# A change to a kernel

A Trainium2 kernel in raw Bass. Each change is traced through the code before it is run; then its result is given, and at the end why.

## The inputs

From the reference program:

~~~python
kernel_name = 'mk_cond_resid_d2_seqx_r2_c152d2'
~~~

The reference program's inputs, by name, type and shape:

~~~text
x: float32 [4, 1024, 1024]
fside_BxSx1_0: float32 [4, 1024, 1]
cond_2048: float32 [4, 1024]
L1_cond_W_emb: float32 [1024, 2048]
L1_cond_b_emb: float32 [2048]
L1_cond_g_norm: float32 [1024]
L1_cond_W_qkv: float32 [1024, 3072]
L1_cond_g_q: float32 [64]
L1_cond_g_k: float32 [64]
L1_cond_W_out: float32 [1024, 1024]
~~~

## The kernel

This version passes the check below. Parts that the changes do not touch are left out, as marked.

~~~python
from contextlib import ExitStack
import concourse.bass as bass
from concourse import mybir
F32 = mybir.dt.float32
F32R = mybir.dt.float32r
BF16 = mybir.dt.bfloat16
I32 = mybir.dt.int32
U8 = mybir.dt.uint8
ALU = mybir.AluOpType
ACT = mybir.ActivationFunctionType
AX = mybir.AxisListType.X
ADD_ALL = bass.bass_isa.ReduceOp.add
P = 128
LOWEST = -3.4028234663852886e38
SIGN = -2147483648
def wait(e, sem, value):
    if not isinstance(value, int) or value > 0:
        e.wait_ge(sem, value)
def wait_apart(e, sem, value, passed):
    e.wait_ge(sem, value)
    e.sem_inc(passed, 1)
def cond_block(nc, x, s_in, cond, w_emb, b_emb, g_norm, w_qkv, g_q, g_k, w_out, out, ctx):
    B, N, D = x.shape
    T = N // P
    KT = D // P
    DH = g_q.shape[0]
    HEADS = D // DH
    PAIRS = HEADS // 2
    TOPK = 10240
    STEPS = 32
    UNROLL = 8
    WARM = 12
    EPS = 1e-6
    HALF = N // 2
    CHUNK = T * N // 4
    NC = B * KT
    assert T == 8 and KT == 8 and PAIRS == 8 and HALF == 512 and DH == 64
    def sem(name):
        return ctx.enter_context(nc.semaphore(name))
    def sb(name, shape, dt=F32):
        return ctx.enter_context(nc.sbuf_tensor(name, shape, dt))
# ... lines 42 to 44 left out
    wemb_v = feat[:].rearrange("p k n -> p (k n)").rearrange("p (k n) -> p k n", k=KT)
    wq = sb("wq", [P, KT, 3, P])
    v2 = sb("v2", [P, 2, T, 2, DH + 1])
    pt = sb("pt", [P, 2, N])
    stage = sb("stage", [P, 4, P], F32R)
    sq = sb("sq", [P, 4, DH])
    qkn = sb("qkn", [P, 4, DH])
    otok = sb("otok", [P, T, P])
    trash = sb("trash", [P, 2, CHUNK], U8)
    gqk = sb("gqk", [P, 2, DH])
    identr = sb("identr", [P, P], F32R)
    ident = identr[:].bitcast(F32)
    heads_t = sb("heads_t", [DH + 1, N])
    tri = sb("tri", [P, P])
    mz = sb("mz", [P, 2, DH + T], F32R)
    mx2 = sb("mx2", [P, 2, T, 2])
    paramsT = sb("paramsT", [P, NC + 24])
    gain = sb("gain", [P, 2 * KT, B])
    s_sb = sb("s_sb", [P, B, T])
    small = {n: sb(n, [P, w]) for n, w in dict(
        ss=4, rs=4, half4=4, rl=T, kmx=T, knm=T, kz=T, krz=T, kw=T, cnt=8, tot4=4, tot=1, eq4=4, neq=1, reach=1,
        pre=1, r0=1, rank=1, carry=1, ssx=T, rsx=T).items()}
    ss, rs, half4, rl = (small[n] for n in ("ss", "rs", "half4", "rl"))
    kmx, knm, kz, krz, kw = (small[n] for n in ("kmx", "knm", "kz", "krz", "kw"))
    cnt, tot4, tot, eq4, neq, reach, pre, r0, rank, carry, ssx, rsx = (
        small[n] for n in ("cnt", "tot4", "tot", "eq4", "neq", "reach", "pre", "r0", "rank", "carry", "ssx", "rsx"))
    state = sb("state", [P, 3], I32)
# ... lines 72 to 75 left out
    thr_f = thr.bitcast(F32)
    inner = ExitStack()
    sB0 = inner.enter_context(nc.sbuf_tensor("sB0", [P, 4, N], F32R))
    sA0 = inner.enter_context(nc.sbuf_tensor("sA0", [P, 4, N], F32R))
    sB1 = inner.enter_context(nc.sbuf_tensor("sB1", [P, 4, N], F32R))
    sA1 = inner.enter_context(nc.sbuf_tensor("sA1", [P, 4, N], F32R))
# ... lines 82 to 95 left out
    pst = ctx.enter_context(nc.psum_tensor("pst", [P, 4, HALF], F32))
    ppv = ctx.enter_context(nc.psum_tensor("ppv", [P, 2, HALF], F32))
    pax = ctx.enter_context(nc.psum_tensor("pax", [P, 2, HALF], F32))
    paxr = pax[:].bitcast(F32R)
    d_par, d_wemb, d_gqk, d_s, d_tb, d_w, d_wo = (
        sem(n) for n in ("d_par", "d_wemb", "d_gqk", "d_s", "d_tb", "d_w", "d_wo"))
# ... lines 102 to 107 left out
        sem(n) for n in ("c_pool", "c_cst", "c_par", "c_parT", "c_cnd", "c_rows", "c_cndT"))
    k_max, k_key, k_exp, k_diag = sem("k_max"), sem("k_key"), sem("k_exp"), sem("k_diag")
    passed = sem("passed")
    y_mask, y_sum, y_up = sem("y_mask"), sem("y_sum"), sem("y_up")
    z_init, z_cnt, z_sum, z_up = sem("z_init"), sem("z_cnt"), sem("z_sum"), sem("z_up")
    f_dve, f_sum, f_tri, f_x1, f_sq, f_rs, f_xr, f_xt, f_ev = (
        sem(n) for n in ("f_dve", "f_sum", "f_tri", "f_x1", "f_sq", "f_rs", "f_xr", "f_xt", "f_ev"))
    a_qkv, a_sq, a_v, a_ss, a_rs, a_nm, a_tr, a_ev, a_row = (
        sem(n) for n in ("a_qkv", "a_sq", "a_v", "a_ss", "a_rs", "a_nm", "a_tr", "a_ev", "a_row"))
    m_s, m_mx, m_cb, m_row, m_ev = (sem(n) for n in ("m_s", "m_mx", "m_cb", "m_row", "m_ev"))
    t_st, t_ex, t_pv, t_mv, t_tk, t_rl, t_on, t_ot, t_oe = (
        sem(n) for n in ("t_st", "t_ex", "t_pv", "t_mv", "t_tk", "t_rl", "t_on", "t_ot", "t_oe"))
    o_wi, o_mm, o_add = sem("o_wi"), sem("o_mm"), sem("o_add")
    x_v = x.rearrange("b (p t) n -> b p t n", t=T)
    out_v = out.rearrange("b (p t) n -> b p t n", t=T)
    wqkv_v = w_qkv.rearrange("(k p) (s i c) -> p k s i c", p=P, s=3, i=PAIRS)
    def qkv_bank(alone, t):
        return ppv[:, 0, :] if alone and t % 2 else pax[:, 0, :]
    def max_banks(alone, j):
        return ppv if alone and (j + j // T) % 2 else pax
    CST = 2
    class Sync:
        def __init__(self, e):
            self.e = e
        def setup(self):
# ... lines 133 to 137 left out
            e.dma_start(params[NC + 16:NC + 24, :], g_norm.rearrange("(k p) -> k p", p=P)).then_inc(d_par, 16)
            e.dma_start(gqk[:, 0, :], g_q.partition_broadcast(P)).then_inc(d_gqk, 16)
            e.dma_start(gqk[:, 1, :], g_k.partition_broadcast(P)).then_inc(d_gqk, 16)
            e.dma_start(wemb_v, w_emb.rearrange("(k p) n -> p k n", p=P)).then_inc(d_wemb, 16)
            self.load_w(0)
        def load_keys(self, b):
            e = self.e
            for t in range(T):
                e.dma_start(keys[:, t, :], x_v[b, :, t, :]).then_inc(d_key[t], 16)
                if t == 0:
                    e.dma_start(tb[:], cond[b, :].partition_broadcast(P)).then_inc(d_tb, 16)
        def load_w(self, i):
            for s in range(3):
                self.e.dma_start(wq[:, :, s, :], wqkv_v[:, :, s, i, :]).then_inc(d_w, 16)
        def search_alone(self, b):
            pass
        def x_tile(self, b, t):
            self.e.dma_start(xin[:, t % 2, :], x_v[b, :, t, :]).then_inc(d_xin[t % 2], 16)
        def finalise_tile(self, b, t):
            e = self.e
            e.wait_ge(f_x1, T * b + t + 1)
            e.dma_start(out_v[b, :, t, :], xin[:, t % 2, :]).then_inc(d_x1[t % 2], 16)
            if t + 2 < T:
                e.wait_ge(d_x1[t % 2], 16 * (T // 2 * b + t // 2 + 1))
                e.wait_ge(f_xr, T * b + t + 1)
                self.x_tile(b, t + 2)
# ... lines 164 to 184 left out
        def residual(self, b, t, c):
            self.e.dma_start(xres[:, c * HALF:(c + 1) * HALF],
                             out_v[b, :, t, c * HALF:(c + 1) * HALF]).then_inc(d_res[c], 16)
        def prep_alone(self, b, kb):
            e = self.e
            if kb is not None:
                e.wait_ge(f_xr, T * (b + 1))
                self.load_keys(kb)
            e.wait_ge(a_qkv, T * (PAIRS * b + 1))
            self.load_w(1)
        def pair(self, b, i, par, search, prep, first):
            e, gp = self.e, PAIRS * b + i
            if prep:
                wait_apart(e, a_qkv, T * (gp + 2), passed)
                self.load_w((i + 2) % PAIRS)
            else:
                e.wait_ge(t_pv, CST + 2 * T * gp)
                e.dma_start(wo[:], w_out.rearrange("(k p) n -> p k n", p=P)).then_inc(d_wo, 16)
        def finish(self):
            for c in range(2):
                self.e.wait_ge(d_y[c], 16 * T * B)
                self.e.wait_ge(d_x1[c], 16 * T // 2 * B)
    class Pool:
        def __init__(self, e):
            self.e = e
        def setup(self):
            e = self.e
            e.memset(scn[:, P:2 * P], 0.0).then_inc(c_pool, 1)
            e.memset(tri[:], 1.0).then_inc(c_pool, 1)
            e.memset(half4[:], -0.5).then_inc(c_pool, 1)
            e.wait_ge(c_pool, 3)
            e.affine_select(out=identr[:], in_=scn[:, P:2 * P], compare_op=ALU.not_equal, fill=1.0, base=0,
                            pattern=[[-1, P]], channel_multiplier=1).then_inc(c_pool, 1)
            e.affine_select(out=tri[:], in_=tri[:], compare_op=ALU.is_gt, fill=0.0, base=0,
                            pattern=[[1, P]], channel_multiplier=-1).then_inc(c_pool, 1)
            e.memset(v2[:, :, :, :, DH:DH + 1], 1.0).then_inc(c_pool, 1)
            e.memset(ones, 1.0).then_inc(c_pool, 1)
            for t in range(T):
                self.keys_tile(0, t)
        def keys_tile(self, b, t):
            e, k = self.e, T * b + t
            wait_apart(e, k_key, 3 * k + 3, passed)
            e.affine_select(out=keys[:, t, :], in_=keys[:, t, :], compare_op=ALU.not_equal, fill=LOWEST,
                            base=t, pattern=[[-1, N]], channel_multiplier=T).then_inc(k_diag, 1)
            wait_apart(e, k_diag, k + 1, passed)
        def search_alone(self, b):
            pass
        def search_sum(self, z):
            e = self.e
            wait_apart(e, z_cnt, CST + 4 * z + 4, passed)
            e.partition_all_reduce(tot4[:], cnt[:, 0:4], P, ADD_ALL).then_inc(z_sum, 1)
        def boundary(self, ob, fb):
            e = self.e
            if fb is None:
                return
            wait_apart(e, f_dve, F_STEPS * fb + 4, passed)
            e.partition_all_reduce(eq4[:], cnt[:, 4:8], P, ADD_ALL).then_inc(f_sum, 1)
            for t in range(T):
                n = T * fb + t
                wait_apart(e, f_sq, n + 1, passed)
                e.tensor_scalar(rsx[:, t:t + 1], ssx[:, t:t + 1], 1.0 / D, EPS, ALU.mult, ALU.add).then_inc(f_rs, 1)
                e.wait_ge(f_rs, 2 * n + 1)
                e.tensor_tensor(rsx[:, t:t + 1], rsx[:, t:t + 1], half4[:, 0:1], ALU.pow).then_inc(f_rs, 1)
        def prep_tile(self, gp, t):
            e, u = self.e, T * gp + t
            wait_apart(e, a_ss, u + 1, passed)
            e.tensor_scalar(rs[:], ss[:], 1.0 / DH, EPS, ALU.mult, ALU.add).then_inc(a_rs, 1)
            e.wait_ge(a_rs, 2 * u + 1)
            e.tensor_tensor(rs[:], rs[:], half4[:], ALU.pow).then_inc(a_rs, 1)
        def prep_rows(self, gp, par):
            e = self.e
            wait_apart(e, a_qkv, T * gp + 1, passed)
            e.memset(sA[par][DH:DH + 1, 0:2, :].bitcast(F32), 0.0).then_inc(a_row, 1)
            e.memset(sA[par][DH:DH + 1, 2:4, :].bitcast(F32), -1.0).then_inc(a_row, 1)
            wait_apart(e, a_row, 2 * (gp + 1), passed)
        def prep_alone(self, b, kb):
            gp = PAIRS * b
            for t in range(T):
                self.prep_tile(gp, t)
                if t == 0:
                    wait_apart(self.e, a_rs, 2 * T * gp + 2, passed)
                    self.prep_rows(gp, 0)
                if kb is not None and t > 0:
                    self.keys_tile(kb, t - 1)
            if kb is not None:
                self.keys_tile(kb, T - 1)
        def pair(self, b, i, par, search, prep, first):
            e, gp = self.e, PAIRS * b + i
            if prep:
                self.prep_rows(gp + 1, 1 - par)
            else:
                wait_apart(e, d_wo, 16 * (b + 1), passed)
                for k in range(KT):
                    cols = slice(k * P, (k + 1) * P)
                    w = e.tensor_tensor(wo[:, k, cols], wo[:, k, cols], ident, ALU.add)
                w.then_inc(o_wi, 1)
            for t in range(T):
                last = prep and t == T - 1
                if search and t % 2 == 1 and not last:
                    self.search_sum(STEPS * b + 4 * i + t // 2)
                if prep:
                    self.prep_tile(gp + 1, t)
                if search and last:
                    z = STEPS * b + 4 * i + t // 2
                    self.search_sum(z)
                    wait_apart(e, z_sum, z + 1, passed)
        def finish(self):
            pass
    class Scalar:
        def __init__(self, e):
            self.e = e
        def setup(self):
            e = self.e
            for t in range(T):
                self.keys_tile(0, t)
            e.wait_ge(c_pool, 3)
            e.activation(carry[:], half4[:, 0:1], ACT.Copy).then_inc(t_ex, CST)
            e.wait_ge(c_par, 1)
            e.activation(paramsT[:], pax[:, 0, 0:NC + 24], ACT.Copy).then_inc(c_parT, 1)
        def keys_tile(self, b, t):
            e, k = self.e, T * b + t
            e.wait_ge(k_max, 2 * k + 2)
            e.activation(keys[:, t, :], keys[:, t, :], ACT.Exp, bias=knm[:, t:t + 1],
                         accum_out=kz[:, t:t + 1]).then_inc(k_exp, 1)
        def search_alone(self, b):
            pass
        def boundary(self, ob, fb):
# ... lines 312 to 315 left out
            if fb is not None:
                for g in range(2):
# ... lines 318 to 326 left out
                    if ob is None and g == 0:
                        e.wait_ge(c_cnd, 1)
                        e.activation(cond_rows.rearrange("b a n -> b (a n)"),
                                     pst[0:B, :, :].rearrange("b a n -> b (a n)"), ACT.Copy).then_inc(c_rows, 1)
                        e.wait_ge(c_cndT, 2)
                    for k in range(KT):
                        wait_apart(e, f_xt, 2 * KT * fb + KT * g + k + 1, passed)
                        e.activation(xnT[:, k, g * HALF:(g + 1) * HALF], ppv[:, k % 2, :], ACT.Identity,
                                     scale=gain[:, k, bass.ds(fb, 1)],
                                     bias=gain[:, KT + k, bass.ds(fb, 1)]).then_inc(f_ev, 1)
            if ob is not None:
                for c in range(2):
                    e.wait_ge(d_y[c], 16 * T * (ob + 1))
        def prep_tile(self, gp, par, t, alone=False):
            e, u = self.e, T * gp + t
            bank = qkv_bank(alone, t)
            e.wait_ge(a_qkv, u + 1)
            wait(e, a_nm, 3 * u)
            e.activation(qkn[:].rearrange("p h d -> p (h d)"), bank[:, 0:4 * DH], ACT.Copy)
            e.activation(sq[:].rearrange("p h d -> p (h d)"), bank[:, 0:4 * DH], ACT.Square).then_inc(a_sq, 1)
            e.activation(v2[:, par, t, :, 0:DH], bank[:, 4 * DH:6 * DH].rearrange("p (h d) -> p h d", h=2),
                         ACT.Copy).then_inc(a_v, 1)
        def stack_tile(self, gp, par, t):
            e, u = self.e, T * gp + t
            e.wait_ge(a_tr, u + 1)
            src = pax[:, 1, :].rearrange("p (h c) -> p h c", h=4)
            cols = slice(t * P, (t + 1) * P)
            e.activation(sB[par][:, :, cols], src, ACT.Copy)
            e.activation(sA[par][0:DH, 2:4, cols], src[DH:P, 2:4, :], ACT.Copy)
            e.activation(sA[par][0:DH, 0:2, cols], src[0:DH, 0:2, :], ACT.Copy).then_inc(a_ev, 1)
        def max_row(self, gp, par, hh):
            e = self.e
            e.wait_ge(m_row, 2 * gp + hh + 1)
            e.activation(sA[par][DH:DH + 1, hh, :], pax[DH:DH + 1, :, :].rearrange("p a b -> p (a b)"),
                         ACT.Copy).then_inc(m_ev, 1)
        def exp(self, gp, hh, kt):
            e, w = self.e, T * (2 * gp + hh) + kt
            e.wait_ge(t_st, w + 1)
            e.wait_ge(t_pv, CST + w - 1)
            e.activation(pt[:, kt % 2, :], pst[:, 2 * (kt % 2):2 * (kt % 2) + 2, :].rearrange("p a b -> p (a b)"),
                         ACT.Exp, scale=DH ** -0.5).then_inc(t_ex, 1)
        def out_move(self, gp, hh):
            e, g = self.e, 2 * gp + hh
            e.wait_ge(t_pv, CST + T * (g + 1))
            e.activation(heads_t[:], ppv[0:DH + 1, :, :].rearrange("p a b -> p (a b)"), ACT.Copy).then_inc(t_mv, 1)
        def out_rows(self, gp, i, h):
            e = self.e
            wait_apart(e, t_ot, 2 * gp + h + 1, passed)
            e.activation(oT[:, i, h * HALF:(h + 1) * HALF], pax[:, 1, :], ACT.Copy).then_inc(t_oe, 1)
        def prep_alone(self, b, kb):
            gp = PAIRS * b
            for t in range(T):
                self.prep_tile(gp, 0, t, True)
                if kb is not None:
                    self.keys_tile(kb, t)
                if t > 0:
                    self.stack_tile(gp, 0, t - 1)
            self.stack_tile(gp, 0, T - 1)
            self.max_row(gp, 0, 0)
        def pair(self, b, i, par, search, prep, first):
            gp = PAIRS * b + i
            self.exp(gp, 0, 0)
            self.max_row(gp, par, 1)
            for t in range(T):
                if t < T - 1:
                    self.exp(gp, 0, t + 1)
                else:
                    self.exp(gp, 1, 0)
                    self.out_move(gp, 0)
                if t == 0 and not first:
                    self.out_rows(gp - 1, i - 1, 0)
                if prep:
                    self.prep_tile(gp + 1, 1 - par, t)
                    if t > 0:
                        self.stack_tile(gp + 1, 1 - par, t - 1)
                if t == 0 and not first:
                    self.out_rows(gp - 1, i - 1, 1)
            for t in range(T):
                if t < T - 1:
                    self.exp(gp, 1, t + 1)
                if prep and t == 1:
                    self.stack_tile(gp + 1, 1 - par, T - 1)
                if prep and t == T // 2:
                    self.max_row(gp + 1, 1 - par, 0)
            self.out_move(gp, 1)
        def finish(self):
            pass
    class Vector:
        def __init__(self, e):
            self.e = e
        def setup(self):
            e = self.e
            e.memset(mz[:].bitcast(F32), 0.0).then_inc(c_cst, 1)
            e.memset(cnt[:], 0.0).then_inc(z_cnt, CST)
            e.memset(kz[:], 0.0).then_inc(t_on, CST)
            for t in range(T):
                self.keys_first(0, t)
# ... lines 424 to 436 left out
        def keys_first(self, b, t):
            e, k, c = self.e, T * b + t, slice(t, t + 1)
            e.wait_ge(d_key[t], 16 * (b + 1))
            e.tensor_reduce(kmx[:, c], keys[:, t, :], axis=AX, op=ALU.max).then_inc(k_max, 1)
            e.wait_ge(k_max, 2 * k + 1)
            e.tensor_scalar(knm[:, c], kmx[:, c], -1.0, None, ALU.mult).then_inc(k_max, 1)
        def keys_last(self, b, t):
            e, k, c = self.e, T * b + t, slice(t, t + 1)
            e.wait_ge(k_exp, k + 1)
            e.reciprocal(krz[:, c], kz[:, c]).then_inc(k_key, 1)
            e.wait_ge(d_s, 16)
            e.wait_ge(k_key, 3 * k + 1)
            e.scalar_tensor_tensor(kw[:, c], krz[:, c], 1.0 / N ** 0.5, s_sb[:, bass.ds(b, 1), t],
                                   ALU.mult, ALU.mult).then_inc(k_key, 1)
            e.wait_ge(d_tb, 16 * (b + 1))
            e.wait_ge(k_key, 3 * k + 2)
            e.scalar_tensor_tensor(keys[:, t, :], tb[:], kw[:, c], keys[:, t, :], ALU.mult, ALU.mult).then_inc(k_key, 1)
        def search_init(self, b):
            e = self.e
            e.wait_ge(k_diag, T * (b + 1))
            e.memset(prefix, 0)
            e.memset(reach[:], float(N * N))
            e.memset(bit[:], SIGN)
            e.memset(cand, SIGN)
            e.memset(thr, 0).then_inc(z_init, 1)
            e.wait_ge(z_init, b + 1)
        def search_count(self, z, c):
            e = self.e
            kv = keys[:].rearrange("p t n -> p (t n)")[:, c * CHUNK:(c + 1) * CHUNK]
            e.wait_ge(z_cnt, CST + 4 * z + c - 1)
            e.tensor_scalar(trash[:, c % 2, :], kv, thr_f, None, ALU.is_ge, ALU.add,
                            accum_out=cnt[:, c:c + 1]).then_inc(z_cnt, 1)
        def search_update(self, z):
            e, n = self.e, 6 * z
            e.wait_ge(z_sum, z + 1)
            e.tensor_reduce(tot[:], tot4[:], axis=AX, op=ALU.add).then_inc(z_up, 1)
            e.wait_ge(z_up, n + 1)
            e.tensor_scalar(acc[:], tot[:], TOPK - 0.5, None, ALU.is_ge).then_inc(z_up, 1)
            e.wait_ge(z_up, n + 2)
            e.tensor_scalar(bit[:], bit[:], 1, None, ALU.logical_shift_right)
            e.copy_predicated(reach[:], acc[:], tot[:])
            e.copy_predicated(prefix, acc[:], cand).then_inc(z_up, 1)
            e.wait_ge(z_up, n + 3)
            e.tensor_tensor(cand, prefix, bit[:], ALU.bitwise_or).then_inc(z_up, 1)
            e.wait_ge(z_up, n + 4)
            e.tensor_scalar(flip[:], cand, 31, -1, ALU.arith_shift_right, ALU.bitwise_xor).then_inc(z_up, 1)
            e.wait_ge(z_up, n + 5)
            e.scalar_tensor_tensor(thr, flip[:], SIGN, cand, ALU.bitwise_or, ALU.bitwise_xor).then_inc(z_up, 1)
            wait_apart(e, z_up, n + 6, passed)
        def search_alone(self, b):
            e = self.e
# ... lines 488 to 490 left out
            with e.Fori(0, STEPS // UNROLL) as q:
                for r in range(UNROLL):
# ... lines 493 to 510 left out
                    e.wait_ge(y_sum, z + 1)
                    e.tensor_reduce(tot[:], pst[:, 0, :], axis=AX, op=ALU.add).then_inc(y_up, 1)
                    e.wait_ge(y_up, n + 5)
                    e.tensor_scalar(acc[:], tot[:], TOPK - 0.5, None, ALU.is_ge).then_inc(y_up, 1)
                    wait_apart(e, y_up, n + 6, passed)
                    e.copy_predicated(reach[:], acc[:], tot[:])
                    e.copy_predicated(state[:], acc[:].broadcast_to([P, 3]), ahead[:, 1, :]).then_inc(y_up, 1)
                    wait_apart(e, y_up, n + 7, passed)
        def boundary(self, ob, fb):
            e = self.e
            if fb is not None:
                n = F_STEPS * fb
                kv = keys[:].rearrange("p t n -> p (t n)")
                for c in range(4):
                    if c > 1:
                        e.wait_ge(f_dve, n + c - 1)
                    e.tensor_scalar(trash[:, c % 2, :], kv[:, c * CHUNK:(c + 1) * CHUNK], thr_f, None, ALU.is_equal,
                                    ALU.add, accum_out=cnt[:, 4 + c:5 + c]).then_inc(f_dve, 1)
                e.wait_ge(f_sum, fb + 1)
                e.tensor_reduce(neq[:], eq4[:], axis=AX, op=ALU.add).then_inc(f_dve, 1)
                e.wait_ge(f_tri, fb + 1)
                e.tensor_reduce(pre[:], ppv[:, 0, 0:4], axis=AX, op=ALU.add).then_inc(f_dve, 1)
                e.wait_ge(f_dve, n + 6)
                e.scalar_tensor_tensor(r0[:], pre[:], neq[:], reach[:], ALU.subtract, ALU.add).then_inc(f_dve, 1)
                e.wait_ge(f_dve, n + 7)
                e.tensor_scalar(rank[:], r0[:], -1.0, float(TOPK), ALU.mult, ALU.add).then_inc(f_dve, 1)
                e.wait_ge(f_dve, n + 8)
            for t in range(T):
                if fb is not None:
# ... lines 540 to 547 left out
        def finalise_tile(self, b, t):
# ... lines 549 to 555 left out
            e.wait_ge(f_dve, n + 2)
            e.tensor_tensor_scan(scn[:], eqm[:], eqm[:], carry[:], ALU.add, ALU.max).then_inc(f_dve, 1)
            e.wait_ge(f_dve, n + 3)
            e.scalar_tensor_tensor(eqm[:], scn[:], rank[:], eqm[:], ALU.is_le, ALU.mult).then_inc(f_dve, 1)
            e.wait_ge(d_xin[t % 2], 16 * (T // 2 * b + t // 2 + 1))
            e.scalar_tensor_tensor(xin[:, t % 2, :], keys[:, t, :], thr_f, xin[:, t % 2, :],
                                   ALU.is_gt, ALU.add).then_inc(f_x1m, 1)
            e.wait_ge(f_dve, n + 4)
            e.wait_ge(f_x1m, T * b + t + 1)
            e.tensor_tensor(xin[:, t % 2, :], xin[:, t % 2, :], eqm[:], ALU.add).then_inc(f_x1, 1)
        def project_tile(self, b, t):
            e = self.e
            for c in range(2):
# ... lines 569 to 572 left out
                    e.wait_ge(d_y[c], 16 * (T * b + t))
                cols = slice(c * HALF, (c + 1) * HALF)
                e.tensor_tensor(yout[:, cols], pst[:, (2 * t + c) % 4, :], xres[:, cols], ALU.add).then_inc(o_add, 1)
        def prep_sums(self, gp, t):
            e, u = self.e, T * gp + t
            e.wait_ge(a_sq, u + 1)
            e.tensor_reduce(ss[:], sq[:], axis=AX, op=ALU.add).then_inc(a_ss, 1)
        def prep_split(self, gp, t):
            e, u = self.e, T * gp + t
            e.wait_ge(a_rs, 2 * u + 2)
            for h in range(4):
                i = e.scalar_tensor_tensor(qkn[:, h, :], qkn[:, h, :], rs[:, h:h + 1],
                                           gqk[:, h // 2, :], ALU.mult, ALU.mult)
            i.then_inc(a_nm, 1)
            wait(e, a_tr, u)
            e.wait_ge(a_nm, 3 * u + 1)
            st = stage[:]
            e.tensor_copy(st[:, 0:2, 0:DH], qkn[:, 0:2, :])
            e.tensor_copy(st[:, 2:4, DH:P], qkn[:, 2:4, :]).then_inc(a_nm, 1)
            e.wait_ge(a_nm, 3 * u + 2)
            e.tensor_tensor(st[:, 0:2, DH:P], qkn[:, 0:2, :], st[:, 0:2, 0:DH].bitcast(F32), ALU.subtract)
            e.tensor_tensor(st[:, 2:4, 0:DH], qkn[:, 2:4, :], st[:, 2:4, DH:P].bitcast(F32),
                            ALU.subtract).then_inc(a_nm, 1)
        def row_max(self, gp, j, alone=False):
            e, v = self.e, 4 * T * gp + 2 * j
            for c in range(2):
                e.wait_ge(m_s, v + c + 1)
                e.tensor_reduce(mx2[:, j // T, j % T, c:c + 1], max_banks(alone, j)[:, c, :], axis=AX,
                                op=ALU.max).then_inc(m_mx, 1)
            if j % T == T - 1:
                e.wait_ge(m_mx, v + 2)
                e.tensor_reduce(mz[:, j // T, DH:DH + T], mx2[:, j // T, :, :], axis=AX, op=ALU.max).then_inc(m_cb, 1)
        def normalise(self, gp, hh):
            e, g = self.e, 2 * gp + hh
            e.wait_ge(t_tk, g + 1)
            ov = ppv[:, :, 0:4 * (DH + 1)].rearrange("p a (q d) -> p a q d", q=4)
            rv = rl[:].rearrange("p (a q) -> p a q", a=2)
            e.reciprocal(rv, ov[:, :, :, DH]).then_inc(t_rl, 1)
            e.wait_ge(t_rl, g + 1)
            for a in range(2):
                i = e.tensor_tensor(otok[:, 4 * a:4 * a + 4, hh * DH:(hh + 1) * DH], ov[:, a, :, 0:DH],
                                    rv[:, a, :].unsqueeze(2).broadcast_to([P, 4, DH]), ALU.mult)
            i.then_inc(t_on, 1)
        def prep_alone(self, b, kb):
            gp = PAIRS * b
            for t in range(T):
                if kb is not None:
                    self.keys_first(kb, t)
                self.prep_sums(gp, t)
                if kb is not None and t > 0:
                    self.keys_last(kb, t - 1)
                self.prep_split(gp, t)
            if kb is not None:
                self.keys_last(kb, T - 1)
            for j in range(2 * T):
                self.row_max(gp, j, True)
        def pair(self, b, i, par, search, prep, first):
            gp = PAIRS * b + i
            if search and first:
                self.search_init(b + 1)
            for t in range(T):
                z = STEPS * b + 4 * i + t // 2
                last = prep and t == T - 1
                if search:
                    self.search_count(z, 2 * (t % 2))
                if not prep and t in (T // 2 - 1, T - 1):
                    self.normalise(gp, t // (T // 2))
                if search:
                    if t % 2 == 1 and not last:
                        self.search_count(z, 3)
                if prep:
                    self.prep_sums(gp + 1, t)
                if search and t % 2 == 0:
                    self.search_count(z, 1)
                elif search and not last:
                    self.search_update(z)
                if prep and t == T - 1:
                    self.normalise(gp, 0)
                if prep:
                    self.prep_split(gp + 1, t)
            if prep:
                for j in range(2 * T):
                    self.row_max(gp + 1, j)
                self.normalise(gp, 1)
            if search and prep:
                self.search_count(z, 3)
                self.search_update(z)
        def finish(self):
            pass
    class Tensor:
        def __init__(self, e):
            self.e = e
        def setup(self):
            e = self.e
            e.wait_ge(d_par, 48)
            e.wait_ge(c_pool, 4)
            e.transpose(pax[:, 0, 0:NC + 24], params, ident[0:NC + 24, 0:NC + 24]).then_inc(c_par, 1)
            e.wait_ge(c_parT, 1)
            e.wait_ge(c_cst, 1)
            e.matmul(ppv[:, 1, 0:P], ident, ident, start=True, stop=True).then_inc(t_pv, CST)
        def search_alone(self, b):
            e = self.e
# ... lines 675 to 721 left out
        def before(self, b):
            e = self.e
            e.wait_ge(f_dve, F_STEPS * b + 4)
            e.matmul(ppv[:, 0, 0:4], tri[:], cnt[:, 4:8], start=True, stop=True).then_inc(f_tri, 1)
# ... lines 726 to 743 left out
        def prep_tile(self, gp, t, alone=False):
            e, u = self.e, T * gp + t
            if t == 0:
                e.wait_ge(d_w, 48 * (gp + 1))
            elif t > 1 or not alone:
                e.wait_ge(a_v, u - 1 if alone else u)
            for k in range(KT):
                i = e.matmul(qkv_bank(alone, t)[:, 0:6 * DH], xnT[:, k, t * P:(t + 1) * P],
                             wq[:, k, :, :].rearrange("p s c -> p (s c)"), start=(k == 0), stop=(k == KT - 1))
            i.then_inc(a_qkv, 1)
        def transpose_tile(self, gp, t):
            e, u = self.e, T * gp + t
            e.wait_ge(a_nm, 3 * u + 3)
            if t > 0:
                e.wait_ge(a_ev, u)
            for h in range(4):
                i = e.transpose(paxr[:, 1, h * P:(h + 1) * P], stage[:, h, :], identr[:])
            i.then_inc(a_tr, 1)
        def score_max(self, gp, par, j, alone=False):
            e, v = self.e, 4 * T * gp + 2 * j
            if j == 0:
                e.wait_ge(a_ev, T * (gp + 1))
                e.wait_ge(a_row, 2 * (gp + 1))
            elif j == T + alone:
                e.wait_ge(m_ev, 2 * gp + 1)
            hh, qt = j // T, j % T
            for c in range(2):
                if j == T and alone or j % T and not alone:
                    e.wait_ge(m_mx, v + c - 1)
                elif alone and j > 1 and j != T + 1:
                    e.wait_ge(m_mx, v + c - 3)
                e.matmul(max_banks(alone, j)[:, c, :], sA[par][0:DH + 1, hh, qt * P:(qt + 1) * P],
                         sA[par][0:DH + 1, 2 + hh, c * HALF:(c + 1) * HALF], start=True, stop=True).then_inc(m_s, 1)
        def max_row(self, gp, hh):
            e = self.e
            e.wait_ge(m_cb, 2 * gp + hh + 1)
            for q in range(T):
                i = e.matmul(pax[0:DH + 1, q // 4, (q % 4) * P:(q % 4 + 1) * P], mz[:, hh, q:q + DH + 1],
                             identr[:], start=True, stop=True)
            i.then_inc(m_row, 1)
        def scores(self, gp, par, hh, kt):
            e, w = self.e, T * (2 * gp + hh) + kt
            if kt == 0:
                e.wait_ge(m_ev, 2 * gp + hh + 1)
            e.wait_ge(t_ex, CST + w - 1)
            for m, (op, k) in enumerate(((sA[par], DH + 1), (sB[par], P))):
                for c in range(2):
                    i = e.matmul(pst[:, 2 * (kt % 2) + c, :], op[0:k, 2 + hh, kt * P:(kt + 1) * P],
                                 op[0:k, hh, c * HALF:(c + 1) * HALF], start=(m == 0), stop=(m == 1),
                                 skip_group_check=True)
            i.then_inc(t_st, 1)
        def values(self, gp, par, hh, kt, between=None):
            e, w = self.e, T * (2 * gp + hh) + kt
            if kt == 0:
                e.wait_ge(t_on, CST + 2 * gp + hh)
            e.wait_ge(t_ex, CST + w + 1)
            for c in range(2):
                i = e.matmul(ppv[0:DH + 1, c, :], v2[:, par, kt, hh, :], pt[:, kt % 2, c * HALF:(c + 1) * HALF],
                             start=(kt == 0), stop=(kt == T - 1))
                if c == 0 and between is not None:
                    between()
            i.then_inc(t_pv, 1)
        def out_tokens(self, gp, hh):
            e, g = self.e, 2 * gp + hh
            e.wait_ge(t_mv, g + 1)
            for q in range(T):
                c = (q % 4) * (DH + 1)
                i = e.transpose(ppv[:, q // 4, c:c + DH + 1], heads_t[:, q * P:(q + 1) * P],
                                ident[0:DH + 1, 0:DH + 1])
            i.then_inc(t_tk, 1)
        def out_rows(self, gp, h):
            e = self.e
            if h == 0:
                e.wait_ge(t_on, CST + 2 * gp + 2)
            else:
                e.wait_ge(t_oe, 2 * gp + 1)
            for t in range(4):
                i = e.transpose(pax[:, 1, t * P:(t + 1) * P], otok[:, 4 * h + t, :], ident)
            i.then_inc(t_ot, 1)
        def prep_alone(self, b, kb):
            e, gp = self.e, PAIRS * b
            wait(e, t_oe, 2 * gp)
            e.wait_ge(f_ev, 2 * KT * (b + 1))
            if isinstance(gp, int) and gp == 0:
                e.wait_ge(c_cndT, 2)
                e.wait_ge(d_gqk, 32)
            for t in range(T):
                self.prep_tile(gp, t, True)
                if t > 0:
                    self.transpose_tile(gp, t - 1)
            self.transpose_tile(gp, T - 1)
            for j in range(2 * T):
                self.score_max(gp, 0, j, True)
                if j == T:
                    self.max_row(gp, 0)
        def pair(self, b, i, par, search, prep, first):
            e, gp = self.e, PAIRS * b + i
            self.scores(gp, par, 0, 0)
            if not first:
                self.out_tokens(gp - 1, 1)
            self.max_row(gp, 1)
            for t in range(T):
                if t < T - 1:
                    self.scores(gp, par, 0, t + 1)
                else:
                    self.scores(gp, par, 1, 0)
                self.values(gp, par, 0, t)
                if t == 0:
                    e.wait_ge(m_ev, 2 * gp + 2)
                    if not first:
                        self.out_rows(gp - 1, 0)
                if prep:
                    self.prep_tile(gp + 1, t)
                if t == 0 and not first:
                    self.out_rows(gp - 1, 1)
                if prep and t > 0:
                    if t == 1 and not first:
                        e.wait_ge(t_oe, 2 * gp)
                    self.transpose_tile(gp + 1, t - 1)
            gaps = ["row" if n == 9 else (n if n < 8 else n - 2 if n > 9 else None)
                    for n in range(3 * T - 6)] if prep else [None] * (3 * T - 6)
            def fill():
                what = gaps.pop(0)
                if what == "row":
                    self.max_row(gp + 1, 0)
                elif what is not None:
                    self.score_max(gp + 1, 1 - par, what)
            self.out_tokens(gp, 0)
            self.scores(gp, par, 1, 1)
            self.scores(gp, par, 1, 2)
            self.values(gp, par, 1, 0)
            if prep:
                self.transpose_tile(gp + 1, T - 1)
            self.values(gp, par, 1, 1)
            fill()
            for t in range(2, T):
                if t < T - 1:
                    self.scores(gp, par, 1, t + 1)
                    fill()
                self.values(gp, par, 1, t, fill)
                fill()
        def finish(self):
            pass
    F_STEPS = 8 + 4 * T
    f_x1m = sem("f_x1m")
    def batch(s, b, search, fb, kb):
        s.pair(b, 0, 0, search, True, True)
        with s.e.Fori(0, (PAIRS - 2) // 2) as ii:
            s.pair(b, 2 * ii + 1, 1, search, True, False)
            s.pair(b, 2 * ii + 2, 0, search, True, False)
        s.pair(b, PAIRS - 1, 1, search, False, False)
        s.boundary(b, fb)
        if fb is not None:
            s.prep_alone(fb, kb)
# ... lines 898 to 911 left out
        def _(e):
            program(Sync(e))
        @block.gpsimd
        def _(e):
            program(Pool(e))
        @block.scalar
        def _(e):
            program(Scalar(e))
        @block.vector
        def _(e):
            program(Vector(e))
        @block.tensor
        def _(e):
            program(Tensor(e))
NAMES = ["x", "fside_BxSx1_0", "cond_2048", "L1_cond_W_emb", "L1_cond_b_emb", "L1_cond_g_norm",
         "L1_cond_W_qkv", "L1_cond_g_q", "L1_cond_g_k", "L1_cond_W_out"]
def kernel(**inputs):
# ... lines 929 to 933 left out
    for name in NAMES:
        a = np.ascontiguousarray(inputs[name])
        arrays[f"in_{name}"] = a
        args.append(nc.dram_tensor(f"in_{name}", a.shape, mybir.dt.from_np(a.dtype), kind="ExternalInput").ap())
    args.append(nc.dram_tensor("out_x", arrays["in_x"].shape, F32, kind="ExternalOutput").ap())
# ... lines 939 to 943 left out
~~~

## The check

Each version is built for the chip and then run in the instruction-level simulator with its race detector on. The run must end, and the outputs must be finite and agree with the reference within bounds. A version can fail by a data race, a semaphore race, a deadlock, NaN or inf, wrong values, a read of memory that it has not written, or a refusal by the build. The simulator fills memory that was never written with NaN and refuses most reads of bytes that still belong to an earlier tile.

## Change 1, to the kernel above

~~~diff
--- before.py
+++ after.py
@@ -48,10 +48,11 @@
     pt = sb("pt", [P, 2, N])
     stage = sb("stage", [P, 4, P], F32R)
     sq = sb("sq", [P, 4, DH])
-    qkn = sb("qkn", [P, 4, DH])
+    qkn = sb("qkn", [P, 2, 4, DH])
     otok = sb("otok", [P, T, P])
-    trash = sb("trash", [P, 2, CHUNK], U8)
+    trash = sb("trash", [P, CHUNK], U8)
     gqk = sb("gqk", [P, 2, DH])
+    gain_qk = sb("gain_qk", [P, DH])
     identr = sb("identr", [P, P], F32R)
     ident = identr[:].bitcast(F32)
     heads_t = sb("heads_t", [DH + 1, N])
@@ -62,7 +63,7 @@
     gain = sb("gain", [P, 2 * KT, B])
     s_sb = sb("s_sb", [P, B, T])
     small = {n: sb(n, [P, w]) for n, w in dict(
-        ss=4, rs=4, half4=4, rl=T, kmx=T, knm=T, kz=T, krz=T, kw=T, cnt=8, tot4=4, tot=1, eq4=4, neq=1, reach=1,
+        ss=8, rs=8, half4=4, rl=T, kmx=T, knm=T, kz=T, krz=T, kw=T, cnt=8, tot4=4, tot=1, eq4=4, neq=1, reach=1,
         pre=1, r0=1, rank=1, carry=1, ssx=T, rsx=T).items()}
     ss, rs, half4, rl = (small[n] for n in ("ss", "rs", "half4", "rl"))
     kmx, knm, kz, krz, kw = (small[n] for n in ("kmx", "knm", "kz", "krz", "kw"))
@@ -112,8 +113,8 @@
     z_init, z_cnt, z_sum, z_up = sem("z_init"), sem("z_cnt"), sem("z_sum"), sem("z_up")
     f_dve, f_sum, f_tri, f_x1, f_sq, f_rs, f_xr, f_xt, f_ev = (
         sem(n) for n in ("f_dve", "f_sum", "f_tri", "f_x1", "f_sq", "f_rs", "f_xr", "f_xt", "f_ev"))
-    a_qkv, a_sq, a_v, a_ss, a_rs, a_nm, a_tr, a_ev, a_row = (
-        sem(n) for n in ("a_qkv", "a_sq", "a_v", "a_ss", "a_rs", "a_nm", "a_tr", "a_ev", "a_row"))
+    a_qkv, a_sq, a_v, a_ss, a_rs, a_hi, a_lo, a_tr, a_ev, a_row, a_g, a_qk = (
+        sem(n) for n in ("a_qkv", "a_sq", "a_v", "a_ss", "a_rs", "a_hi", "a_lo", "a_tr", "a_ev", "a_row", "a_g", "a_qk"))
     m_s, m_mx, m_cb, m_row, m_ev = (sem(n) for n in ("m_s", "m_mx", "m_cb", "m_row", "m_ev"))
     t_st, t_ex, t_pv, t_mv, t_tk, t_rl, t_on, t_ot, t_oe = (
         sem(n) for n in ("t_st", "t_ex", "t_pv", "t_mv", "t_tk", "t_rl", "t_on", "t_ot", "t_oe"))
@@ -219,6 +220,9 @@
                             pattern=[[1, P]], channel_multiplier=-1).then_inc(c_pool, 1)
             e.memset(v2[:, :, :, :, DH:DH + 1], 1.0).then_inc(c_pool, 1)
             e.memset(ones, 1.0).then_inc(c_pool, 1)
+            e.wait_ge(d_gqk, 32)
+            e.tensor_tensor(gain_qk[:], gqk[:, 0, :], gqk[:, 1, :], ALU.mult).then_inc(a_g, 1)
+            e.wait_ge(a_g, 1)
             for t in range(T):
                 self.keys_tile(0, t)
         def keys_tile(self, b, t):
@@ -247,13 +251,27 @@
                 e.tensor_tensor(rsx[:, t:t + 1], rsx[:, t:t + 1], half4[:, 0:1], ALU.pow).then_inc(f_rs, 1)
         def prep_tile(self, gp, t):
             e, u = self.e, T * gp + t
+            cols = slice(4 * (t % 2), 4 * (t % 2) + 4)
+            st, qk = stage, qkn[:, t % 2]
             wait_apart(e, a_ss, u + 1, passed)
-            e.tensor_scalar(rs[:], ss[:], 1.0 / DH, EPS, ALU.mult, ALU.add).then_inc(a_rs, 1)
-            e.wait_ge(a_rs, 2 * u + 1)
-            e.tensor_tensor(rs[:], rs[:], half4[:], ALU.pow).then_inc(a_rs, 1)
-        def prep_rows(self, gp, par):
+            e.tensor_scalar(rs[:, cols], ss[:, cols], 1.0 / DH, EPS, ALU.mult, ALU.add).then_inc(a_rs, 1)
+            e.wait_ge(a_rs, 4 * u + 1)
+            e.tensor_tensor(rs[:, cols], rs[:, cols], half4[:], ALU.pow).then_inc(a_rs, 1)
+            wait_apart(e, a_qk, u + 1, passed)
+            e.wait_ge(a_rs, 4 * u + 2)
+            e.tensor_tensor(qk, qk, rs[:, cols].unsqueeze(2).broadcast_to([P, 4, DH]), ALU.mult).then_inc(a_rs, 1)
+            e.wait_ge(a_rs, 4 * u + 3)
+            e.tensor_tensor(qk[:, 0:2, :], qk[:, 0:2, :], gain_qk[:].unsqueeze(1).broadcast_to([P, 2, DH]),
+                            ALU.mult).then_inc(a_rs, 1)
+            if not isinstance(u, int) or u > 0:
+                wait_apart(e, a_tr, u, passed)
+            wait_apart(e, a_rs, 4 * u + 4, passed)
+            e.tensor_copy(st[:, 0:2, 0:DH], qk[:, 0:2, :])
+            e.tensor_copy(st[:, 2:4, DH:P], qk[:, 2:4, :]).then_inc(a_hi, 1)
+        def prep_rows(self, gp, par, tiles):
             e = self.e
             wait_apart(e, a_qkv, T * gp + 1, passed)
+            wait_apart(e, a_hi, tiles, passed)
             e.memset(sA[par][DH:DH + 1, 0:2, :].bitcast(F32), 0.0).then_inc(a_row, 1)
             e.memset(sA[par][DH:DH + 1, 2:4, :].bitcast(F32), -1.0).then_inc(a_row, 1)
             wait_apart(e, a_row, 2 * (gp + 1), passed)
@@ -262,8 +280,7 @@
             for t in range(T):
                 self.prep_tile(gp, t)
                 if t == 0:
-                    wait_apart(self.e, a_rs, 2 * T * gp + 2, passed)
-                    self.prep_rows(gp, 0)
+                    self.prep_rows(gp, 0, T * gp + 1)
                 if kb is not None and t > 0:
                     self.keys_tile(kb, t - 1)
             if kb is not None:
@@ -271,7 +288,7 @@
         def pair(self, b, i, par, search, prep, first):
             e, gp = self.e, PAIRS * b + i
             if prep:
-                self.prep_rows(gp + 1, 1 - par)
+                self.prep_rows(gp + 1, 1 - par, T * (gp + 1))
             else:
                 wait_apart(e, d_wo, 16 * (b + 1), passed)
                 for k in range(KT):
@@ -279,15 +296,13 @@
                     w = e.tensor_tensor(wo[:, k, cols], wo[:, k, cols], ident, ALU.add)
                 w.then_inc(o_wi, 1)
             for t in range(T):
-                last = prep and t == T - 1
-                if search and t % 2 == 1 and not last:
-                    self.search_sum(STEPS * b + 4 * i + t // 2)
                 if prep:
                     self.prep_tile(gp + 1, t)
-                if search and last:
+                if search and t % 2 == 1:
                     z = STEPS * b + 4 * i + t // 2
                     self.search_sum(z)
-                    wait_apart(e, z_sum, z + 1, passed)
+                    if t == T - 1:
+                        wait_apart(e, z_sum, z + 1, passed)
         def finish(self):
             pass
     class Scalar:
@@ -341,9 +356,10 @@
             e, u = self.e, T * gp + t
             bank = qkv_bank(alone, t)
             e.wait_ge(a_qkv, u + 1)
-            wait(e, a_nm, 3 * u)
-            e.activation(qkn[:].rearrange("p h d -> p (h d)"), bank[:, 0:4 * DH], ACT.Copy)
+            wait(e, a_ss, u)
             e.activation(sq[:].rearrange("p h d -> p (h d)"), bank[:, 0:4 * DH], ACT.Square).then_inc(a_sq, 1)
+            wait(e, a_lo, u - 1)
+            e.activation(qkn[:, t % 2].rearrange("p h d -> p (h d)"), bank[:, 0:4 * DH], ACT.Copy).then_inc(a_qk, 1)
             e.activation(v2[:, par, t, :, 0:DH], bank[:, 4 * DH:6 * DH].rearrange("p (h d) -> p h d", h=2),
                          ACT.Copy).then_inc(a_v, 1)
         def stack_tile(self, gp, par, t):
@@ -379,8 +395,9 @@
                 self.prep_tile(gp, 0, t, True)
                 if kb is not None:
                     self.keys_tile(kb, t)
-                if t > 0:
-                    self.stack_tile(gp, 0, t - 1)
+                if t > 1:
+                    self.stack_tile(gp, 0, t - 2)
+            self.stack_tile(gp, 0, T - 2)
             self.stack_tile(gp, 0, T - 1)
             self.max_row(gp, 0, 0)
         def pair(self, b, i, par, search, prep, first):
@@ -396,16 +413,16 @@
                 if t == 0 and not first:
                     self.out_rows(gp - 1, i - 1, 0)
                 if prep:
+                    if t > 1:
+                        self.stack_tile(gp + 1, 1 - par, t - 2)
                     self.prep_tile(gp + 1, 1 - par, t)
-                    if t > 0:
-                        self.stack_tile(gp + 1, 1 - par, t - 1)
                 if t == 0 and not first:
                     self.out_rows(gp - 1, i - 1, 1)
             for t in range(T):
                 if t < T - 1:
                     self.exp(gp, 1, t + 1)
-                if prep and t == 1:
-                    self.stack_tile(gp + 1, 1 - par, T - 1)
+                if prep and t < 2:
+                    self.stack_tile(gp + 1, 1 - par, T - 2 + t)
                 if prep and t == T // 2:
                     self.max_row(gp + 1, 1 - par, 0)
             self.out_move(gp, 1)
@@ -463,8 +480,8 @@
         def search_count(self, z, c):
             e = self.e
             kv = keys[:].rearrange("p t n -> p (t n)")[:, c * CHUNK:(c + 1) * CHUNK]
-            e.wait_ge(z_cnt, CST + 4 * z + c - 1)
-            e.tensor_scalar(trash[:, c % 2, :], kv, thr_f, None, ALU.is_ge, ALU.add,
+            e.wait_ge(z_cnt, CST + 4 * z + c)
+            e.tensor_scalar(trash[:], kv, thr_f, None, ALU.is_ge, ALU.add,
                             accum_out=cnt[:, c:c + 1]).then_inc(z_cnt, 1)
         def search_update(self, z):
             e, n = self.e, 6 * z
@@ -522,9 +539,9 @@
                 n = F_STEPS * fb
                 kv = keys[:].rearrange("p t n -> p (t n)")
                 for c in range(4):
-                    if c > 1:
-                        e.wait_ge(f_dve, n + c - 1)
-                    e.tensor_scalar(trash[:, c % 2, :], kv[:, c * CHUNK:(c + 1) * CHUNK], thr_f, None, ALU.is_equal,
+                    if c > 0:
+                        e.wait_ge(f_dve, n + c)
+                    e.tensor_scalar(trash[:], kv[:, c * CHUNK:(c + 1) * CHUNK], thr_f, None, ALU.is_equal,
                                     ALU.add, accum_out=cnt[:, 4 + c:5 + c]).then_inc(f_dve, 1)
                 e.wait_ge(f_sum, fb + 1)
                 e.tensor_reduce(neq[:], eq4[:], axis=AX, op=ALU.add).then_inc(f_dve, 1)
@@ -576,23 +593,14 @@
         def prep_sums(self, gp, t):
             e, u = self.e, T * gp + t
             e.wait_ge(a_sq, u + 1)
-            e.tensor_reduce(ss[:], sq[:], axis=AX, op=ALU.add).then_inc(a_ss, 1)
+            e.tensor_reduce(ss[:, 4 * (t % 2):4 * (t % 2) + 4], sq[:], axis=AX, op=ALU.add).then_inc(a_ss, 1)
         def prep_split(self, gp, t):
             e, u = self.e, T * gp + t
-            e.wait_ge(a_rs, 2 * u + 2)
-            for h in range(4):
-                i = e.scalar_tensor_tensor(qkn[:, h, :], qkn[:, h, :], rs[:, h:h + 1],
-                                           gqk[:, h // 2, :], ALU.mult, ALU.mult)
-            i.then_inc(a_nm, 1)
-            wait(e, a_tr, u)
-            e.wait_ge(a_nm, 3 * u + 1)
-            st = stage[:]
-            e.tensor_copy(st[:, 0:2, 0:DH], qkn[:, 0:2, :])
-            e.tensor_copy(st[:, 2:4, DH:P], qkn[:, 2:4, :]).then_inc(a_nm, 1)
-            e.wait_ge(a_nm, 3 * u + 2)
-            e.tensor_tensor(st[:, 0:2, DH:P], qkn[:, 0:2, :], st[:, 0:2, 0:DH].bitcast(F32), ALU.subtract)
-            e.tensor_tensor(st[:, 2:4, 0:DH], qkn[:, 2:4, :], st[:, 2:4, DH:P].bitcast(F32),
-                            ALU.subtract).then_inc(a_nm, 1)
+            st, qk = stage, qkn[:, t % 2]
+            e.wait_ge(a_hi, u + 1)
+            e.tensor_tensor(st[:, 0:2, DH:P], qk[:, 0:2, :], st[:, 0:2, 0:DH].bitcast(F32), ALU.subtract)
+            e.tensor_tensor(st[:, 2:4, 0:DH], qk[:, 2:4, :], st[:, 2:4, DH:P].bitcast(F32),
+                            ALU.subtract).then_inc(a_lo, 1)
         def row_max(self, gp, j, alone=False):
             e, v = self.e, 4 * T * gp + 2 * j
             for c in range(2):
@@ -619,9 +627,11 @@
                 if kb is not None:
                     self.keys_first(kb, t)
                 self.prep_sums(gp, t)
+                if t > 0:
+                    self.prep_split(gp, t - 1)
                 if kb is not None and t > 0:
                     self.keys_last(kb, t - 1)
-                self.prep_split(gp, t)
+            self.prep_split(gp, T - 1)
             if kb is not None:
                 self.keys_last(kb, T - 1)
             for j in range(2 * T):
@@ -632,31 +642,32 @@
                 self.search_init(b + 1)
             for t in range(T):
                 z = STEPS * b + 4 * i + t // 2
-                last = prep and t == T - 1
-                if search:
-                    self.search_count(z, 2 * (t % 2))
-                if not prep and t in (T // 2 - 1, T - 1):
-                    self.normalise(gp, t // (T // 2))
-                if search:
-                    if t % 2 == 1 and not last:
-                        self.search_count(z, 3)
                 if prep:
                     self.prep_sums(gp + 1, t)
+                    if t == T - 1:
+                        self.normalise(gp, 0)
+                    if t > 0:
+                        self.prep_split(gp + 1, t - 1)
+                elif t == T // 2:
+                    self.normalise(gp, 0)
                 if search and t % 2 == 0:
+                    if t > 0:
+                        self.search_update(z - 1)
+                    self.search_count(z, 0)
                     self.search_count(z, 1)
-                elif search and not last:
-                    self.search_update(z)
-                if prep and t == T - 1:
-                    self.normalise(gp, 0)
-                if prep:
-                    self.prep_split(gp + 1, t)
+                elif search:
+                    self.search_count(z, 2)
+                    if prep and t == T - 1:
+                        self.prep_split(gp + 1, t)
+                    self.search_count(z, 3)
+            if prep and not search:
+                self.prep_split(gp + 1, T - 1)
+            if search:
+                self.search_update(STEPS * b + 4 * i + 3)
             if prep:
                 for j in range(2 * T):
                     self.row_max(gp + 1, j)
-                self.normalise(gp, 1)
-            if search and prep:
-                self.search_count(z, 3)
-                self.search_update(z)
+            self.normalise(gp, 1)
         def finish(self):
             pass
     class Tensor:
@@ -753,7 +764,7 @@
             i.then_inc(a_qkv, 1)
         def transpose_tile(self, gp, t):
             e, u = self.e, T * gp + t
-            e.wait_ge(a_nm, 3 * u + 3)
+            e.wait_ge(a_lo, u + 1)
             if t > 0:
                 e.wait_ge(a_ev, u)
             for h in range(4):
@@ -829,8 +840,9 @@
                 e.wait_ge(d_gqk, 32)
             for t in range(T):
                 self.prep_tile(gp, t, True)
-                if t > 0:
-                    self.transpose_tile(gp, t - 1)
+                if t > 1:
+                    self.transpose_tile(gp, t - 2)
+            self.transpose_tile(gp, T - 2)
             self.transpose_tile(gp, T - 1)
             for j in range(2 * T):
                 self.score_max(gp, 0, j, True)
@@ -852,14 +864,14 @@
                     e.wait_ge(m_ev, 2 * gp + 2)
                     if not first:
                         self.out_rows(gp - 1, 0)
+                if prep and t > 1:
+                    if t == 2 and not first:
+                        e.wait_ge(t_oe, 2 * gp)
+                    self.transpose_tile(gp + 1, t - 2)
                 if prep:
                     self.prep_tile(gp + 1, t)
                 if t == 0 and not first:
                     self.out_rows(gp - 1, 1)
-                if prep and t > 0:
-                    if t == 1 and not first:
-                        e.wait_ge(t_oe, 2 * gp)
-                    self.transpose_tile(gp + 1, t - 1)
             gaps = ["row" if n == 9 else (n if n < 8 else n - 2 if n > 9 else None)
                     for n in range(3 * T - 6)] if prep else [None] * (3 * T - 6)
             def fill():
@@ -870,6 +882,8 @@
                     self.score_max(gp + 1, 1 - par, what)
             self.out_tokens(gp, 0)
             self.scores(gp, par, 1, 1)
+            if prep:
+                self.transpose_tile(gp + 1, T - 2)
             self.scores(gp, par, 1, 2)
             self.values(gp, par, 1, 0)
             if prep:
~~~

### Trace

1. The diff in order.
   - Storage: `qkn` gains a slot dimension `[P,2,4,DH]`, `trash` loses one (`[P,CHUNK]`), `gain_qk [P,DH]` is new, and `ss`/`rs` grow to 8 columns.
   - Semaphores: `a_nm` goes; `a_hi`, `a_lo`, `a_g`, `a_qk` come.
   - Pool: setup builds `gain_qk`. `prep_tile` now scales `qkn` and writes the high halves of `stage`. `prep_rows` waits on `a_hi`. `search_sum` follows `prep_tile`.
   - Scalar: Square comes before Copy, Copy goes into `qkn[:, t % 2]`, and `stack_tile` lags by two.
   - Vector: `search_count` and the boundary counts use one `trash`; `prep_sums` uses `ss` slots; `prep_split` only subtracts; the `prep_alone` and `pair` orders change.
   - Tensor: `transpose_tile` waits on `a_lo` and lags by two.

2. Space. `qkn` +1024 B, `trash` −2048 B, `gain_qk` +256 B, `ss`/`rs` +32 B: a net shrink of 736 B per partition. Three semaphores are added net. Does either overflow? SBUF shrinks, and the printed names stay below the 256 semaphores on the core, of which some are reserved.

3. Who writes `gain_qk` before its first read? Pool waits `d_gqk` 32, which is both gqk loads at 16 each, multiplies with `then_inc(a_g, 1)`, then waits `a_g` 1. All readers are later Pool instructions. Sync issues both loads in its setup without waiting on Pool in the printed lines.

4. Operand legality on Pool. Every operand of Pool's new instructions (`gqk`, `gain_qk`, `qkn`, `rs`, `stage`) is in SBUF; PSUM is still read by Scalar's activations. `rs[:, cols].unsqueeze(2).broadcast_to([P,4,DH])` matches `qk` `[P,4,DH]`, and `gain_qk[:].unsqueeze(1)` matches `[P,2,DH]`. The copies write `stage`, declared F32R. Vector subtracts the stored high half through a bitcast, so hi + lo reproduces the value.

5. Algebra. Does dropping the gain from k alter scores? Both q heads get gq·gk elementwise and k gets only its `rs`; the dot product sums q·k·gq·gk as before. Columns 0:2 of `qkn` are q, as the old `gqk[:, h // 2, :]` shows. The finite result is the same up to rounding.

6. Pool's own chain. At u=0: `a_rs` goes 1 (affine), 2 (pow), 3 (rs multiply), 4 (gain), with waits 1, 2, 3, 4 in between. At u=9 the waits are 37, 38, 39, 40. Each tile adds exactly four, only from Pool. The final wait comes before the copies, so the page's warning that Q7 cores do not wait for one another is met. The first copy has no increment, but each core works through its own instructions in order, so `a_hi` from the second covers it.

7. `qkn` slots. Slot t%2 at u is rewritten by Scalar after `wait(e, a_lo, u - 1)`, meaning subtract u−2 is finished; that subtract followed `a_hi` u−1, hence Pool's in-place multiplies. T=8 is even, so parity holds from pair to pair. For u=0 and 1 the value is −1 or 0 and `wait` skips it rightly. Pool reads after `a_qk` u+1.

8. `sq` and `ss`. Square at u waits `a_ss` u, so reduce u−1 has read `sq`. Could `prep_sums(u+2)` overwrite the `ss` columns Pool reads at u? Vector runs `prep_split(u)` before it, which waits `a_hi` u+1, later than Pool's read. At a pair's end `prep_split(T-1)` comes before the next pair's sums in both branches.

9. `stage` is still single. Pool's write at u waits `a_tr` u (transpose u−1 finished); Vector's low halves follow `a_hi` u+1; the transpose follows `a_lo` u+1. Pool→Vector→Tensor is a complete chain, and `a_tr` returns to Pool.

10. PSUM bank 1 of `pax`. In `pair`, transpose of tile 0 moves to t==2, with `wait_ge(t_oe, 2 * gp)` moved along, so out_rows evacuations precede it. When `first`, the `m_ev` wait at t==0 covers the max row. Later tiles wait `a_ev` u. Bank 0 is reused only after `a_v`, which Scalar issues after Square and Copy. Banks stay apart.

11. Deadlock in `pair`, middle trip t=5. Tensor transposes tile 3, needing `a_lo` of 3: Vector's t=4 step, after sums 4, which needs Scalar's tile 4 from Tensor's t=4. Pool tile 3 needs transpose 2, done at Tensor's t=4. Scalar stacks 3, then takes tile 5, whose Copy needs `a_lo` of 3. All of it points backward. Vector t=6 does `search_update(z-1)`; Pool's sum follows prep_tile(5), which needs transpose 4 at Tensor t=6, which needs only split 4 from Vector t=5.

12. Tail of `pair`: Vector does sums 7, normalise 0, split 6, count 2, split 7, count 3. Does normalise 0 block split 6 while Tensor wants it? Tensor issues transpose 5, matmul 7, `out_tokens(gp, 0)`, scores(1,1), only then transpose 6; `out_tokens` needs Scalar's `out_move`, which precedes stack 5. Scalar's second loop stacks 6 after exp(1,1) and 7 after exp(1,2); Tensor offers scores(1,1), transpose 6, scores(1,2), values(1,0), transpose 7. The orders agree. Pool tile 7 needs transpose 6 only, then sums the search; Vector's update follows, then row_max.

13. `prep_alone` last trips: Pool tile 7 needs transpose 6, which needs split 6 (Vector t=7) and `a_ev` through tile 5 (Scalar t=7). Scalar then stacks 6, Tensor does 7. `keys_last(t-1)` comes after split t−1, before Pool's `keys_tile(t-1)`, which itself follows Pool tile t; tile t waits transpose t−1, which needs split t−1 only. No cycle forms.

14. Last pair without prep: normalise 0 at t=4, normalise 1 after the update; the update waits Pool, which waits `d_wo` and counts; `d_wo` does not depend on these normalises, and the counts from t=4 on follow normalise 0, whose `t_tk` needs no count of this pair. Search steps: updates at t=2, 4, 6 and the end give four per pair.

15. `trash`: count c waits `CST+4z+c`, so every earlier count is finished; boundary counts wait `n+c`. `cnt` reuse at z+1 follows `z_sum` in update z.

16. `search_alone`, `boundary` and others are partly left out, so whether their left-out lines name `trash` or `a_nm` cannot be settled.

17. Forecast: no fault was found. The riskiest new access is Pool's write of the single `stage`, closed by `wait_apart(e, a_tr, u, passed)`, followed by the two-slot `qkn` rewrite under `a_lo` u−1. A pass is expected.

Verdict before the run: it passes the check (chance of passing: 86 in 100).

### Result

The version passed the check.

## Why change 1 passed

A near version failed with a data race:

~~~text
RaceCondition: Serialization hazard (Pool instruction with Q7 core 4 writing SBUF partitions 64-79 then Pool instruction with Q7 core 0 writing SBUF partitions 64-79): the earlier instruction is Pool instruction #46 and engine Pool is only synchronized with Pool instructions through #44 when the current instruction issues; two Q7 cores both reading, or both writing, the same 16 SBUF partitions at the same time can corrupt data and hang the Pool engine (seen on trn2 hardware). Make the Pool engine wait for the earlier instruction's completion before it issues the current one.
Earlier instruction:
[cut]
~~~

From that version to this one:

~~~diff
--- before.py
+++ after.py
@@ -269,7 +269,8 @@
             e.tensor_copy(st[:, 0:2, 0:DH], qk[:, 0:2, :])
             e.tensor_copy(st[:, 2:4, DH:P], qk[:, 2:4, :]).then_inc(a_hi, 1)
-        def prep_rows(self, gp, par):
+        def prep_rows(self, gp, par, tiles):
             e = self.e
             wait_apart(e, a_qkv, T * gp + 1, passed)
+            wait_apart(e, a_hi, tiles, passed)
             e.memset(sA[par][DH:DH + 1, 0:2, :].bitcast(F32), 0.0).then_inc(a_row, 1)
             e.memset(sA[par][DH:DH + 1, 2:4, :].bitcast(F32), -1.0).then_inc(a_row, 1)
@@ -280,5 +281,5 @@
                 self.prep_tile(gp, t)
                 if t == 0:
-                    self.prep_rows(gp, 0)
+                    self.prep_rows(gp, 0, T * gp + 1)
                 if kb is not None and t > 0:
                     self.keys_tile(kb, t - 1)
@@ -288,5 +289,5 @@
             e, gp = self.e, PAIRS * b + i
             if prep:
-                self.prep_rows(gp + 1, 1 - par)
+                self.prep_rows(gp + 1, 1 - par, T * (gp + 1))
             else:
                 wait_apart(e, d_wo, 16 * (b + 1), passed)
~~~

`prep_rows` is where it could most easily break. Its memsets write `sA[par][DH:DH + 1, ...]`, which starts at partition 64, so Pool's core 0 does that work. The new `prep_tile` ends with `tensor_copy` into `stage`, whose operands start at partition 0, so core 4 writes partitions 64-79. The rule comes from the message: two Q7 cores both writing the same 16 partitions need the earlier instruction's completion first, even though the buffers differ. The Trainium skill's GPSIMD page adds that consecutive Pool instructions are no barrier between cores.

The near version lacked `wait_apart(e, a_hi, tiles, passed)`. Its message reports core 4 then core 0, both writing 64-79, with Pool synchronized only through #44 while #46 was open. The message does not name the pair; it is likely the second `stage` copy and the first memset, in `prep_alone` after tile 0.

The counts fit: after tile 0 of `prep_alone`, `a_hi` stands at `T * gp + 1`; at the start of `pair`, before any tile of `gp + 1`, it stands at `T * (gp + 1)`. Both are the exact totals, so the last copies are finished. The earlier passing kernel had `wait_apart(self.e, a_rs, 2 * T * gp + 2, passed)` at that place in `prep_alone`; the change removed it because `a_rs` no longer marks the tile's last Pool instruction.

The trace in hindsight. No step decided the real risk. Step 1 lists the `a_hi` wait, but no step tests the memsets at partition 64; step 6 applies the core warning only inside `prep_tile`, and step 17 ranks the `stage` write first. Steps 7 to 15 do close the slot and order risks.

Three "only" claims are false.
- Step 11, "needs only split 4": transpose 4 also waits `a_ev`, through tile 3.
- Step 12, "needs transpose 6 only": Pool tile 7 also waits `a_ss` and `a_qk`.
- Step 13, "needs split t−1 only": `transpose_tile` also waits `a_ev` for earlier tiles.

None makes a cycle. Step 15's "boundary counts wait `n+c`" is also too wide: `if c > 0` leaves boundary count 0 without a wait. The result settles step 16's doubt about left-out lines for the simulator; nothing here was run on a chip.

To carry over. When a change alters the last Pool instruction before one whose operand starts at another partition, recompute which Q7 core serves each 16-partition block, and where two different cores both read or both write one block, check that a wait or an explicit drain covers the new last instruction's completion, even when the two touch different buffers.
